# Regrouping the expert stage from units (0, 1, 2) and (3) to two equal pairs, with new start times for both groups in the static plan

A Trainium2 kernel in raw Bass, reviewed for correctness before it was run.

## The reference

~~~python
import numpy as np
import jax
import jax.numpy as jnp
def _softmax(x, axis=-1):
    return jax.nn.softmax(x, axis=axis)
def _gelu(x):
    return jax.nn.gelu(x, approximate=True)
def _silu(x):
    return jax.nn.silu(x)
def _sigmoid(x):
    return jax.nn.sigmoid(x)
def _layernorm(x, axis=-1, eps=1e-05):
    m = jnp.mean(x, axis=axis, keepdims=True)
    v = jnp.var(x, axis=axis, keepdims=True)
    return (x - m) / jnp.sqrt(v + eps)
def _scatter_add(tgt, idx, src, axis=0):
    return tgt.at[idx].add(src)
def _segment_sum(src, seg, n):
    return jax.ops.segment_sum(src, seg, n)
kernel_name = 'mk_audio_tower_d1_tok_audfeat512_r4_99af03'
def setup_inputs(seed: int=0):
    np.random.seed(seed)
    _w = jnp.asarray
    def _rec_inputs():
        import jax
        import jax.numpy as jnp
        _rk = jax.random.key(seed)
        x = -0.000392918 + 0.999932 * jax.random.normal(jax.random.fold_in(_rk, 1), (8, 256, 128), jnp.float32)
        return x
    x = _rec_inputs()
    def _L0_tok_setup():
        import jax, jax.numpy as jnp
        import numpy as np
        B, T, D, H = (8, 1024, 128, 128)
        def _linear_params(key, d_in, d_out):
            k1, k2 = jax.random.split(key)
            bound = 1.0 / np.sqrt(d_in)
            W = jax.random.uniform(k1, (d_in, d_out), jnp.float32, -bound, bound)
            b = jax.random.uniform(k2, (d_out,), jnp.float32, -bound, bound)
            return (W, b)
        def _log_g(z):
            return jnp.where(z >= 0, jnp.log(jax.nn.relu(z) + 0.5), -jax.nn.softplus(-z))
        key = jax.random.key(seed)
        kx, kf, ki, kh = jax.random.split(key, 4)
        x = jax.random.normal(kx, (B, T, D), dtype=jnp.float32)
        Wf, bf = _linear_params(kf, D, H)
        Wi, bi = _linear_params(ki, D, H)
        Wh, bh = _linear_params(kh, D, H)
        return {'x': x, 'Wf': Wf, 'bf': bf, 'Wi': Wi, 'bi': bi, 'Wh': Wh, 'bh': bh}
    _L0_tok_all = _L0_tok_setup()
    _L0_tok_in = {k: v for k, v in _L0_tok_all.items() if k in ('Wf', 'bf', 'Wi', 'bi', 'Wh', 'bh')}
    del _L0_tok_all
    def _L0_attn_setup():
        import jax, jax.numpy as jnp
        import numpy as np
        NUM_HEADS = 8
        key = jax.random.key(seed)
        k1, k2, k3 = jax.random.split(key, 3)
        B, N, C = (4, 512, 128)
        x = jax.random.normal(k1, (B, N, C), dtype=jnp.float32)
        q_w = jax.random.normal(k2, (C, C), dtype=jnp.float32) * 0.02
        kv_w = jax.random.normal(k3, (2 * C, C), dtype=jnp.float32) * 0.02
        return {'x': x, 'q_w': q_w, 'kv_w': kv_w}
    _L0_attn_all = _L0_attn_setup()
    _L0_attn_in = {k: v for k, v in _L0_attn_all.items() if k in ('q_w', 'kv_w')}
    del _L0_attn_all
    def _L0_ffn_setup():
        import jax, jax.numpy as jnp
        import numpy as np
        B, S, D = (4, 512, 128)
        I = 96
        E = 16
        K = 2
        def _inv_softplus(v):
            return float(np.log(np.expm1(v)))
        def swiglu5(h, alpha, gate_scale, up_shift, gate_clamp_raw, up_clamp_raw):
            gate_clamp = jax.nn.softplus(gate_clamp_raw)
            up_clamp = jax.nn.softplus(up_clamp_raw)
            g = jnp.clip(h[..., ::2], -gate_clamp, gate_clamp)
            u = jnp.clip(h[..., 1::2], -up_clamp, up_clamp)
            return g * jax.nn.sigmoid(g * alpha) * gate_scale * (u + up_shift)
        key = jax.random.key(seed)
        ks = jax.random.split(key, 10)
        std = 0.02
        raw = _inv_softplus(7.0)
        act = jnp.array([1.702, 1.0, 1.0, raw, raw], dtype=jnp.float32)
        return {'x': jax.random.normal(ks[0], (B, S, D), dtype=jnp.float32), 'gate_w': jax.random.normal(ks[1], (D, E), dtype=jnp.float32) * 0.01, 'gate_b': jnp.zeros((E,), dtype=jnp.float32), 'shared_w1': jax.random.normal(ks[2], (D, 2 * I), dtype=jnp.float32) * std, 'shared_b1': jnp.zeros((2 * I,), dtype=jnp.float32), 'shared_w2': jax.random.normal(ks[3], (I, D), dtype=jnp.float32) * std, 'shared_b2': jnp.zeros((D,), dtype=jnp.float32), 'shared_act': act, 'expert_w1': jax.random.normal(ks[4], (E, D, 2 * I), dtype=jnp.float32) * std, 'expert_b1': jnp.zeros((E, 2 * I), dtype=jnp.float32), 'expert_w2': jax.random.normal(ks[5], (E, I, D), dtype=jnp.float32) * std, 'expert_b2': jnp.zeros((E, D), dtype=jnp.float32), 'expert_act': jnp.tile(act[None, :], (E, 1))}
    _L0_ffn_all = _L0_ffn_setup()
    _L0_ffn_in = {k: v for k, v in _L0_ffn_all.items() if k in ('gate_w', 'gate_b', 'shared_w1', 'shared_b1', 'shared_w2', 'shared_b2', 'shared_act', 'expert_w1', 'expert_b1', 'expert_w2', 'expert_b2', 'expert_act')}
    del _L0_ffn_all
    return {'x': x, 'L0_tok_Wf': _L0_tok_in['Wf'], 'L0_tok_bf': _L0_tok_in['bf'], 'L0_tok_Wi': _L0_tok_in['Wi'], 'L0_tok_bi': _L0_tok_in['bi'], 'L0_tok_Wh': _L0_tok_in['Wh'], 'L0_tok_bh': _L0_tok_in['bh'], 'L0_attn_q_w': _L0_attn_in['q_w'], 'L0_attn_kv_w': _L0_attn_in['kv_w'], 'L0_ffn_gate_w': _L0_ffn_in['gate_w'], 'L0_ffn_gate_b': _L0_ffn_in['gate_b'], 'L0_ffn_shared_w1': _L0_ffn_in['shared_w1'], 'L0_ffn_shared_b1': _L0_ffn_in['shared_b1'], 'L0_ffn_shared_w2': _L0_ffn_in['shared_w2'], 'L0_ffn_shared_b2': _L0_ffn_in['shared_b2'], 'L0_ffn_shared_act': _L0_ffn_in['shared_act'], 'L0_ffn_expert_w1': _L0_ffn_in['expert_w1'], 'L0_ffn_expert_b1': _L0_ffn_in['expert_b1'], 'L0_ffn_expert_w2': _L0_ffn_in['expert_w2'], 'L0_ffn_expert_b2': _L0_ffn_in['expert_b2'], 'L0_ffn_expert_act': _L0_ffn_in['expert_act']}
def reference(x, L0_tok_Wf, L0_tok_bf, L0_tok_Wi, L0_tok_bi, L0_tok_Wh, L0_tok_bh, L0_attn_q_w, L0_attn_kv_w, L0_ffn_gate_w, L0_ffn_gate_b, L0_ffn_shared_w1, L0_ffn_shared_b1, L0_ffn_shared_w2, L0_ffn_shared_b2, L0_ffn_shared_act, L0_ffn_expert_w1, L0_ffn_expert_b1, L0_ffn_expert_w2, L0_ffn_expert_b2, L0_ffn_expert_act):
    import jax
    import jax.numpy as jnp
    def _L0_tok_ref(x, Wf, bf, Wi, bi, Wh, bh):
        import jax, jax.numpy as jnp
        import numpy as np
        B, T, D, H = (8, 1024, 128, 128)
        def _linear_params(key, d_in, d_out):
            k1, k2 = jax.random.split(key)
            bound = 1.0 / np.sqrt(d_in)
            W = jax.random.uniform(k1, (d_in, d_out), jnp.float32, -bound, bound)
            b = jax.random.uniform(k2, (d_out,), jnp.float32, -bound, bound)
            return (W, b)
        def _log_g(z):
            return jnp.where(z >= 0, jnp.log(jax.nn.relu(z) + 0.5), -jax.nn.softplus(-z))
        b, t, h = (x.shape[0], x.shape[1], Wf.shape[1])
        zf = x @ Wf + bf
        zi = x @ Wi + bi
        zh = x @ Wh + bh
        diff = jax.nn.softplus(-zf) - jax.nn.softplus(-zi)
        log_f = -jax.nn.softplus(diff)
        log_i = -jax.nn.softplus(-diff)
        log_h0 = jnp.full((b, 1, h), jnp.log(jnp.float32(0.5)), dtype=x.dtype)
        log_tilde_h = _log_g(zh)
        log_val = jnp.concatenate([log_h0, log_i + log_tilde_h], axis=1)
        a_star = jnp.concatenate([jnp.zeros((b, 1, h), dtype=x.dtype), log_f], axis=1)
        log_h = a_star + jax.lax.cumlogsumexp(log_val - a_star, axis=1)
        return jnp.exp(log_h)
    def _L0_attn_ref(x, q_w, kv_w):
        import jax, jax.numpy as jnp
        import numpy as np
        NUM_HEADS = 8
        B, N, C = x.shape
        H = NUM_HEADS
        D = C // H
        halfB = B // 2
        q = (x @ q_w.T).reshape(B, N, H, D)
        kv = (x @ kv_w.T).reshape(B, N, 2, H, D)
        k, v = (kv[:, :, 0], kv[:, :, 1])
        k = jnp.concatenate([k[halfB:], k[:halfB]], axis=0)
        v = jnp.concatenate([v[halfB:], v[:halfB]], axis=0)
        scores = jnp.einsum('bnhd,bmhd->bhnm', q, k) / jnp.sqrt(jnp.float32(C))
        prob = jax.nn.softmax(scores, axis=-1)
        out = jnp.einsum('bhnm,bmhd->bndh', prob, v).reshape(B, N, C)
        return out
    def _L0_ffn_ref(x, gate_w, gate_b, shared_w1, shared_b1, shared_w2, shared_b2, shared_act, expert_w1, expert_b1, expert_w2, expert_b2, expert_act):
        import jax, jax.numpy as jnp
        import numpy as np
        B, S, D = (4, 512, 128)
        I = 96
        E = 16
        K = 2
        def _inv_softplus(v):
            return float(np.log(np.expm1(v)))
        def swiglu5(h, alpha, gate_scale, up_shift, gate_clamp_raw, up_clamp_raw):
            gate_clamp = jax.nn.softplus(gate_clamp_raw)
            up_clamp = jax.nn.softplus(up_clamp_raw)
            g = jnp.clip(h[..., ::2], -gate_clamp, gate_clamp)
            u = jnp.clip(h[..., 1::2], -up_clamp, up_clamp)
            return g * jax.nn.sigmoid(g * alpha) * gate_scale * (u + up_shift)
        shape = x.shape
        xf = x.reshape(-1, shape[-1])
        h = xf @ shared_w1 + shared_b1
        t = swiglu5(h, shared_act[0], shared_act[1], shared_act[2], shared_act[3], shared_act[4])
        z = t @ shared_w2 + shared_b2
        gate_logits = xf @ gate_w + gate_b
        gate_probs = jax.nn.softmax(gate_logits, -1)
        w, idx = jax.lax.top_k(gate_probs, K)
        w = w / jnp.sum(w, axis=-1, keepdims=True)
        cw = jnp.sum(jax.nn.one_hot(idx, E, dtype=xf.dtype) * w[..., None], axis=1)
        he = jnp.einsum('nd,edh->enh', xf, expert_w1) + expert_b1[:, None, :]
        a = expert_act
        te = swiglu5(he, a[:, 0, None, None], a[:, 1, None, None], a[:, 2, None, None], a[:, 3, None, None], a[:, 4, None, None])
        oe = jnp.einsum('enh,ehd->end', te, expert_w2) + expert_b2[:, None, :]
        y = jnp.einsum('ne,end->nd', cw, oe)
        return (y + z).reshape(shape)
    h = _L0_tok_ref(x, L0_tok_Wf, L0_tok_bf, L0_tok_Wi, L0_tok_bi, L0_tok_Wh, L0_tok_bh)
    h = h + _L0_attn_ref(_layernorm(h, axis=-1), L0_attn_q_w, L0_attn_kv_w)
    h = h + _L0_ffn_ref(_layernorm(h, axis=-1), L0_ffn_gate_w, L0_ffn_gate_b, L0_ffn_shared_w1, L0_ffn_shared_b1, L0_ffn_shared_w2, L0_ffn_shared_b2, L0_ffn_shared_act, L0_ffn_expert_w1, L0_ffn_expert_b1, L0_ffn_expert_w2, L0_ffn_expert_b2, L0_ffn_expert_act)
    return h
_drawn_inputs = setup_inputs
def setup_inputs(seed=0):
    import zlib
    import numpy as np
    out = dict(_drawn_inputs(seed))
    spreads = {'L0_ffn_gate_b': (0.0, 0.8),
     'L0_ffn_shared_b1': (0.0, 0.8),
     'L0_ffn_shared_b2': (0.0, 0.8),
     'L0_ffn_expert_b1': (0.0, 0.8),
     'L0_ffn_expert_b2': (0.0, 0.8)}
    factors = {'L0_tok_bf': 3.504,
     'L0_tok_bi': 4.863,
     'L0_attn_q_w': 8.0,
     'L0_attn_kv_w': 8.0,
     'L0_ffn_gate_w': 8.0,
     'L0_ffn_shared_w1': 8.0,
     'L0_ffn_shared_w2': 8.0,
     'L0_ffn_shared_act': 8.0,
     'L0_ffn_expert_w1': 8.0,
     'L0_ffn_expert_w2': 8.0,
     'L0_ffn_expert_act': 8.0}
    for name, (base, spread) in spreads.items():
        noise = np.random.default_rng([zlib.crc32(name.encode()), seed]).standard_normal(out[name].shape)
        drawn = base * np.exp(spread * noise) if base else spread * noise
        out[name] = jnp.asarray(drawn.astype(out[name].dtype))
    for name, factor in factors.items():
        out[name] = (out[name] * factor).astype(out[name].dtype)
    return out
~~~

## The kernel before

This version passed the check below.

Parts that the change does not touch are left out, as marked.

~~~python
from contextlib import ExitStack
import numpy as np
import concourse.bass as bass
from concourse import mybir
F32 = mybir.dt.float32
F32R = mybir.dt.float32r
BF16 = mybir.dt.bfloat16
I32 = mybir.dt.int32
U32 = mybir.dt.uint32
ALU = mybir.AluOpType
ACT = mybir.ActivationFunctionType
AX_X = mybir.AxisListType.X
P = 128
B, T, D = 8, 256, 128
N = T + 1
W = N + 1
UNITS = B // 2
H, DH = 8, 16
PAIRS = H // 2
E, I = 16, 96
TOPK = 2
CH = 5
SCORE_SCALE = float(D) ** -0.5
EPS = 1e-5
SET_EXP_LN = 6
SET_EXP_TANH = 0
GROUPS = ((0, 1, 2), (3,))
SLOTS = P
QUAD = 4
def blocks_of(group):
    chosen = TOPK * 2 * N * len(group)
    blocks = (chosen - E) // SLOTS + E
    return -(-blocks // QUAD) * QUAD
NB = [blocks_of(g) for g in GROUPS]
NBMAX = max(NB)
QUADS = [n // QUAD for n in NB]
QUAD0 = [sum(QUADS[:g]) for g in range(len(GROUPS))]
GROUP_OF = {u: g for g, units in enumerate(GROUPS) for u in units}
NWR, NXS, NXT, NF, NYS, NGT = 3, 3, 2, 2, 2, 4
WCOLS = 2 * I + P
PAR = ("GHI", "GLO", "UHI", "ULO", "HA", "WSC")
NPAR = len(PAR)
GHI, GLO, UHI, ULO, HA, WSC = range(NPAR)
CONSTS = {}
_at = 0
for _name, _n in (("wtok", 3 * P), ("btok", 3), ("cmat", P), ("omat", P), ("wq", P), ("wk", P), ("wv", P),
                  ("ident", P), ("ones32", 64), ("mask8", P), ("maskp", 2), ("hot", H), ("gate_w", E),
                  ("gate_b", E), ("iota5", CH * E), ("order", P), ("thr", 17), ("iotab", NBMAX), ("eidx", 1),
                  ("tri", P), ("ones", P), ("below", 3 * E), ("below128", E), ("wsh", WCOLS), ("bias", WCOLS),
                  ("shared", 1), ("upshift", 1), ("ptab", 5), ("psh", 5)):
    CONSTS[_name] = (_at, _at + _n)
    _at += _n
NCONST = _at
NFIRST = CONSTS["wq"][0]
KR = 96
NSLOT = 4
LOW = 64
STAGES = {
    "T": [("token", t, k) for k, t in enumerate((0.0, 2.0, 4.0, 8.0, 11.0, 14.0, 17.0, 20.0, 23.0, 26.0))],
    "A": [("center", 0.0, 1), ("variance", 2.0, 1), ("scale", 5.0, 1), ("project", 7.0)]
    + [("max", 18.0 + 0.75 * (8 * s + 4 * c + t) + 1.5 * s, s, c, t) for s in range(2) for c in range(2) for t in range(PAIRS)]
    + [(n, 24.6 + d + 9.0 * s, s) for s in range(2) for n, d in (("mlast", 0.0), ("mtop", 0.6), ("plast", 1.2))],
    "B": [("value", 0.0)]
    + [("st", 1.0 + 0.75 * (8 * s + 4 * c + t) + 3.0 * s, s, c, t) for s in range(2) for c in range(2) for t in range(PAIRS)]
    + [(n, 7.5 + d + 9.0 * s, s) for s in range(2) for n, d in (("pv", 0.0), ("norm", 2.0))]
    + [("center", 20.0, 2), ("variance", 21.5, 2), ("scale", 23.5, 2), ("gate", 25.0), ("route", 26.0, 0),
       ("xrow", 26.5), ("route", 27.0, 1), ("shared", 28.0), ("route", 28.5, 2), ("sact", 30.0), ("zrow", 34.0)],
}
STARTS = {"T": (0.0, 32.0, 70.0, 112.0), "A": (31.0, 68.0, 110.0, 150.0), "B": (72.0, 112.0, 152.0, 190.0)}
GROUP_START = (181.0, 227.0)
QUAD_START = (216.0, 258.5)
def group_pieces(g):
    chunks = CH * len(GROUPS[g])
    out = [("count", 0.0, g), ("blocks", 0.3, g), ("begin", 0.6, g), ("taken", 0.9, g), ("place", 1.0, g), ("select", 1.2, g)]
    out += [("scatter", 2.0 + 1.0 * i, g, i // 2, i % 2) for i in range(2 * chunks)]
    begin = QUAD_START[g] - GROUP_START[g]
    pace = 4.2
    for q in range(QUADS[g]):
        out += [("weights", begin - 8.0 + pace * q, g, q), ("load", begin - 4.0 + pace * q, g, q),
                ("turn", begin + pace * q, g, q), ("up", begin + 1.0 + pace * q, g, q),
                ("down", begin + 5.2 + pace * q, g, q)]
    end = begin + 5.0 + pace * QUADS[g]
    out += [("gather", end + 1.6 * i, g, i) for i in range(chunks)]
    out += [("combine", end + 3.0 + 1.6 * i, g, i) for i in range(chunks)]
    return out
def plan():
    at = []
    for stage, pieces in STAGES.items():
        for u in range(UNITS):
            at += [(STARTS[stage][u] + when, name, u, *rest) for name, when, *rest in pieces]
    for g in range(len(GROUPS)):
        at += [(GROUP_START[g] + when, name, *rest) for name, when, *rest in group_pieces(g)]
    return [piece for _, *piece in sorted(at, key=lambda x: x[0])]
SLOTS_OF = {"max": ("max",), "mlast": ("mlast",), "plast": ("plast",), "st": ("st",), "pv": ("pv",),
            "center": ("cent",), "variance": ("var",), "scale": ("xc",), "project": ("q", "k"),
            "value": ("v0", "v1"), "gate": ("gate",), "xrow": ("xrow",), "shared": ("sg", "su"), "zrow": ("zrow",),
            "count": ("count", "place"), "begin": ("begin",), "select": ("select",), "turn": ("turn",), "up": ("up",),
            "down": ("down",)}
def slot_uses(pieces):
    uses = []
    for piece, *numbers in pieces:
        names = SLOTS_OF.get(piece, ())
        if piece == "token" and numbers[1] == 0:
            names, numbers = ("zf", "zi", "zh"), numbers[:1]
        uses += [(n, *numbers) for n in names]
    return uses
PLAN = plan()
USES = {name: n for n, name in enumerate(slot_uses(PLAN))}
def build(nc, x_in, consts_in, wcat_in, spill, xs_out, ys_out, out):
    ctx = ExitStack()
    with ctx:
        def sb(name, shape, dt=F32):
            return ctx.enter_context(nc.sbuf_tensor(name, shape, dt))
        def sem(name):
            return ctx.enter_context(nc.semaphore(name))
        cst = sb("cst", [P, NCONST])
        one = sb("one", [P, 1])
        eps = sb("eps", [P, 1])
        credit = sb("credit", [P, 1])
        arena = sb("arena", [P, 18 * 512])
        _used = [0]
        def part(*shape):
            n = int(np.prod(shape))
            a, _used[0] = _used[0], _used[0] + n
            names = "abcd"[:len(shape)]
            sizes = dict(zip(names, shape))
            return arena[:, a:a + n].rearrange(f"p ({' '.join(names)}) -> p {' '.join(names)}", **sizes)
        xt = part(2, T)
        zs = part(3, 2, T)
        earg = zs
        fexp = part(2, T)
        zmin = part(3, 2, T)
        zpos = part(2, T)
        zabs = part(2, 2, T)
        dlog = part(2, T)
        wlog = part(2, T)
        drel = part(2, T)
        half = part(2, T)
        gate = part(2, T)
        state = part(2, T)
        rmax = sb("rmax", [P, 2, N])
        _used[0] = 0
        xturn = part(NXT, QUAD, P)
        gq = part(NF, QUAD, P)
        uq = part(NF, QUAD, P)
        tq = part(NF, QUAD, P)
        ysb = part(NYS, QUAD, P)
        gat = part(NGT, TOPK, P)
        xs = part(NXS, QUAD, P)
        h1 = sb("h1", [P, 3, 2, W])
        xn1 = sb("xn1", [P, 2, W])
        stat1 = sb("stat1", [P, 2, W])
        qhl = sb("qhl", [P, 2, 2, W], F32R)
        khl = sb("khl", [P, 2, 2, W], F32R)
        qh, ql, kh, kl = qhl[:, 0], qhl[:, 1], khl[:, 0], khl[:, 1]
        qs = [sb(f"qs{i}", [KR + H, 2, PAIRS, W], F32R) for i in range(2)]
        ks = [sb(f"ks{i}", [KR + H, 2, PAIRS, 2, W], F32R) for i in range(2)]
        vpad = sb("vpad", [P, 2, 2, H, 32])
        vlast = sb("vlast", [P, 2, P])
        bq = sb("bq", [KR, 2, 4 * P + 8], F32R)
        bk = sb("bk", [KR + H, 2, 4 * P + 8], F32R)
        mx = sb("mx", [P, 2, 2, H])
        mxl = sb("mxl", [P, 2])
        pt = sb("pt", [P, 2, H, W])
        pl = sb("pl", [P, 2, W])
        rden = sb("rden", [P, W])
        h2n = sb("h2n", [P, 2, W])
        xn2 = sb("xn2", [P, 2, W])
        stat2 = sb("stat2", [P, 2, W])
        chunks_all = CH * UNITS
        gl = sb("gl", [P, CH, E])
        top = sb("top", [P, CH, 8])
        tix = sb("tix", [P, CH, 8], U32)
        rest = sb("rest", [P, CH, E])
        tix2 = sb("tix2", [P, CH, 8], U32)
        tixf = sb("tixf", [P, TOPK, CH])
        oh = sb("oh", [P, TOPK, chunks_all, E], BF16)
        both = sb("both", [P, chunks_all, 3, E], BF16)
        gm = sb("gm", [P, 3, CH])
        wts = sb("wts", [P, TOPK, chunks_all])
        prod = sb("prod", [P, TOPK, CH * 3, E])
        slotf = sb("slotf", [P, TOPK, CH * 3])
        sidx = sb("sidx", [P, TOPK, chunks_all], I32)
        cb = sb("cb", [P, 2 * P + 4 * E], BF16)
        tri, ones_b = cb[:, 0:P], cb[:, P:2 * P]
        below, below128 = cb[:, 2 * P:2 * P + 3 * E], cb[:, 2 * P + 3 * E:]
        junk = sb("junk", [P, 17])
        blk = sb("blk", [P, 1], BF16)
        endb = sb("endb", [P, 1])
        inb = sb("inb", [P, NBMAX])
        oht = sb("oht", [P, len(GROUPS), NBMAX], F32R)
        ohs = sb("ohs", [P, 2], F32R)
        elist = sb("elist", [P, len(GROUPS), NBMAX], I32)
        bpar = sb("bpar", [P, len(GROUPS), NPAR, NBMAX])
        tab = sb("tab", [P, 2, 5])
        clt = sb("clt", [P, 3, 2, 2])
        ptab = sb("ptab", [P, 2, NPAR])
        bhl = sb("bhl", [P, WCOLS], F32R)
        xrow = sb("xrow", [P, chunks_all, P])
        zrow = sb("zrow", [P, chunks_all, P])
        sgb = sb("sgb", [P, 2, W])
        sub = sb("sub", [P, 2, W])
        stb = sb("stb", [P, 2, W])
        wr = sb("wr", [P, NWR, QUAD, WCOLS])
        slot_mem = [ctx.enter_context(nc.psum_tensor(f"slot{i}", [P, 2, 512], F32)) for i in range(NSLOT)]
        def const(name):
            a, b = CONSTS[name]
            return cst[:, a:b]
        ident = const("ident")
        full = [sem(f"psum_full{i}") for i in range(NSLOT)]
        free = [sem(f"psum_free{i}") for i in range(NSLOT)]
        s_first, s_const = sem("first_loaded"), sem("const_loaded")
        s_x, s_out = sem("x_loaded"), sem("out_stored")
        s_init, s_clear, s_hot = sem("constants_set"), sem("tiles_cleared"), sem("hot_rows_written")
        s_zero, s_blank, s_ks = sem("tiles_zeroed"), sem("slots_blanked"), sem("keys_cleared")
        s_seta, s_setd = sem("act_setup"), sem("dve_setup")
        s_wr = [sem(f"weights{i}") for i in range(NWR)]
        s_xs = [sem(f"slots_loaded{i}") for i in range(NXS)]
        s_ys = [sem(f"slots_stored{i}") for i in range(NYS)]
        s_gt = [sem(f"gathered{i}") for i in range(NGT)]
        s_sc = [sem(f"scattered{i}") for i in range(len(GROUPS))]
        names = ("zmin zpos zabs ef ti tm dlog wlog rmax half drel rfac gfac dec trm rar fin ed eq er "
                 "efin rg rr den term state rec es h1 rs1 rs2 qh kh vpad spill_q spill_k stack bq bk nm "
                 "nml rden h2n gl top tix rest tixf oh both gd gexp gw xrow sth sgg ste zrow end oht "
                 "prod slotf sidx bpar gclip th gg te mix comb").split()
        S = {n: sem("r_" + n) for n in names}
        block = ctx.enter_context(nc.Block())
        def ge(eng, name, value):
            if value > 0:
                eng.wait_ge(S[name] if isinstance(name, str) else name, value)
        def slot(*name):
            return slot_mem[USES[name] % NSLOT]
        def take(eng, *name):
            ge(eng, free[USES[name] % NSLOT], USES[name] // NSLOT)
        def filled(eng, *name):
            eng.wait_ge(full[USES[name] % NSLOT], USES[name] // NSLOT + 1)
        def released(eng, *name):
            eng.wait_ge(free[USES[name] % NSLOT], USES[name] // NSLOT + 1)
        def fill(instr, *name):
            instr.then_inc(full[USES[name] % NSLOT], 1)
        def release(instr, *name):
            instr.then_inc(free[USES[name] % NSLOT], 1)
        def run(pieces):
            for piece, *numbers in PLAN:
                if piece in pieces:
                    pieces[piece](*numbers)
        x_units = x_in.rearrange("p (u s t) -> u p s t", u=UNITS, s=2)
        out_units = out.rearrange("(s u) n c -> u s n c", s=2)
        NSTACK = 9
        SETUP = 9
        INIT = 4
        ZEROED = 6
        def chunk(u, k):
            return CH * u + k
        def rows(k):
            return 2 if k == CH - 1 else P
        def tokens(tile, k):
            if k == CH - 1:
                return tile[:, :, N - 1]
            s, c = divmod(k, 2)
            return tile[:, s, c * P:(c + 1) * P]
        def first_unit(g):
            return GROUPS[g][0]
        def group_chunks(g):
            return CH * len(GROUPS[g])
        def quad(n):
            g = max(g for g in range(len(GROUPS)) if QUAD0[g] <= n)
            return g, n - QUAD0[g]
        @block.sync
        def _(sp):
            sp.dma_start(xt, x_units[0]).then_inc(s_x, 16)
# ... lines 272 to 274 left out
            blank = vpad[:, :, :, :, :].rearrange("p a b h x -> p (a b h x)")
            for g in range(len(GROUPS)):
                n = NB[g] * SLOTS * P // P // 1024
                sp.dma_start(xs_out[g].rearrange("(p m) f -> p (m f)", p=P).rearrange("p (m f) -> p m f", m=n),
# ... lines 279 to 329 left out
            def combine(g, i):
                u, k = GROUPS[g][i // CH], i % CH
                dst = out_units[u]
                if k in (1, 3):
# ... lines 334 to 379 left out
        def _(pool):
# ... lines 381 to 391 left out
            def scatter(g, i, k):
                u, c = GROUPS[g][i // CH], i % CH
                n = chunk(u, c)
                if (i, k) == (0, 0):
                    pool.wait_ge(s_blank, 16 * len(GROUPS))
                    ge(pool, "sidx", g + 1)
                    ge(pool, "xrow", GROUPS[g][-1] + 1)
                    for v in GROUPS[g]:
                        released(pool, "xrow", v)
                g_.indirect_dma_start(out=xs_out[g], out_offset=bass.IndirectOffsetOnAxis(
                    ap=sidx[0:rows(c), k, n:n + 1], axis=0), in_=xrow[0:rows(c), n, :], in_offset=None).then_inc(s_sc[g], 16)
            def gather(g, i):
                u, c = GROUPS[g][i // CH], i % CH
                n = chunk(u, c)
                if i == 0:
# ... lines 407 to 417 left out
        def _(act):
# ... lines 419 to 478 left out
            def value(u):
                if u == 0:
                    act.wait_ge(s_blank, 16 * len(GROUPS))
                ge(act, "h2n", 2 * u)
                for s in range(2):
# ... lines 484 to 573 left out
        def _(dve):
# ... lines 575 to 788 left out
            def combine(g, i):
                u, c = GROUPS[g][i // CH], i % CH
                n, r = chunk(u, c), rows(c)
                dve.wait_ge(s_gt[n % NGT], 32 * (n // NGT + 1))
# ... lines 793 to 843 left out
        def _(pe):
# ... lines 845 to 979 left out
            def count(g):
                n, m = chunk(first_unit(g), 0), group_chunks(g)
                take(pe, "count", g)
                ge(pe, "both", GROUPS[g][-1] + 1)
                for c in range(m):
                    last = mm(slot("count", g)[0:3 * E, 0, 0:1], both[:, n + c, :, :].rearrange("p r e -> p (r e)"),
# ... lines 986 to 1045 left out
def layout(inputs):
# ... lines 1047 to 1071 left out
    iota5 = np.repeat(np.tile(np.arange(E, dtype=np.float32), CH)[None], P, axis=0)
# ... lines 1073 to 1090 left out
    parts = {
# ... lines 1092 to 1099 left out
        "ones": np.ones((P, P), np.float32), "below": np.tile(lower, 3), "below128": lower * np.float32(SLOTS),
# ... lines 1101 to 1106 left out
def kernel(**inputs):
# ... lines 1108 to 1111 left out
    args = [nc.dram_tensor(k, a.shape, mybir.dt.from_np(a.dtype), kind="ExternalInput").ap() for k, a in arrays.items()]
    out = nc.dram_tensor("out", (B, N, D), F32, kind="ExternalOutput").ap()
    spill = nc.dram_tensor("spill", (UNITS, 4, P, 2, W), F32, kind="Internal").ap()
    xs = [nc.dram_tensor(f"xs{g}", (n * SLOTS, D), F32, kind="Internal").ap() for g, n in enumerate(NB)]
    ys = [nc.dram_tensor(f"ys{g}", (n * SLOTS, D), F32, kind="Internal").ap() for g, n in enumerate(NB)]
# ... lines 1117 to 1120 left out
~~~

## The change

The four units are split into two equal expert groups, so that routing, scatter and expert matmuls of units 0 and 1 can start while units 2 and 3 are still in attention. Group 0 moves from 181 to 141 on the plan's time line and its first quad from 216 to 166. Group 1 starts at 217, with quads from 242. Block counts, quad counts and PSUM slot numbers are derived from `GROUPS` and the sorted plan, so only the three tables change.

~~~diff
--- before.py
+++ after.py
@@ -23,9 +23,9 @@
 SCORE_SCALE = float(D) ** -0.5
 EPS = 1e-5
 SET_EXP_LN = 6
 SET_EXP_TANH = 0
-GROUPS = ((0, 1, 2), (3,))
+GROUPS = ((0, 1), (2, 3))
 SLOTS = P
 QUAD = 4
 def blocks_of(group):
     chosen = TOPK * 2 * N * len(group)
@@ -66,10 +66,10 @@
     + [("center", 20.0, 2), ("variance", 21.5, 2), ("scale", 23.5, 2), ("gate", 25.0), ("route", 26.0, 0),
        ("xrow", 26.5), ("route", 27.0, 1), ("shared", 28.0), ("route", 28.5, 2), ("sact", 30.0), ("zrow", 34.0)],
 }
 STARTS = {"T": (0.0, 32.0, 70.0, 112.0), "A": (31.0, 68.0, 110.0, 150.0), "B": (72.0, 112.0, 152.0, 190.0)}
-GROUP_START = (181.0, 227.0)
-QUAD_START = (216.0, 258.5)
+GROUP_START = (141.0, 217.0)
+QUAD_START = (166.0, 242.0)
 def group_pieces(g):
     chunks = CH * len(GROUPS[g])
     out = [("count", 0.0, g), ("blocks", 0.3, g), ("begin", 0.6, g), ("taken", 0.9, g), ("place", 1.0, g), ("select", 1.2, g)]
     out += [("scatter", 2.0 + 1.0 * i, g, i // 2, i % 2) for i in range(2 * chunks)]
~~~

## The check

The check is the build for the chip, then a run in the instruction-level simulator with its race detector on. The run must end, and the outputs must be finite and agree with the reference within bounds. The ways it can end:

A. it passes
B. a data race: two accesses to the same memory (SBUF, PSUM or DRAM) that nothing orders, a PSUM bank conflict among them
C. a semaphore race: a wait that different increments can meet, or an increment or clear that is not ordered with a wait and can change what the wait sees
D. deadlock or hang: instructions wait on each other for ever, whether the build finds the cycle, the simulator stops, or the run times out
E. NaN or inf turns up in an output or on the way
F. wrong values: finite, but they differ from the reference by more than the check allows
G. a read of memory that was never written or still holds another tile's data, or an access out of bounds
H. the build refuses the kernel: no space, an operand or instruction that the hardware rules do not allow, or a check of the builder such as low-precision accumulation
I. the chip stops the program with an error

## The review, before the run

**Sizes.** `blocks_of` for two units gives chosen = 2056, 2040 // 128 + 16 = 31, rounded to 32. So NB = [32, 32], QUADS = [8, 8], QUAD0 = [0, 8] and NBMAX = 32 (it was 40).
- The blanking DMA uses n = 32 * 128 // 1024 = 4, exact against the 1024 columns of `vpad`.
- `prod` and `slotf` are sized for 15 chunks and now need 10. The old group 1 already used only 5.
- `oh`, `both`, `wts` and `sidx` are indexed over all 20 chunks.

**Semaphore totals.** Gathers still visit chunks 0..19 in order, so `32 * (n // NGT + 1)` on `s_gt[n % NGT]` holds. The `both`, `xrow` and `sidx` waits in the visible lines derive from `GROUPS[g][-1] + 1` or `g + 1`. The four `free` and `full` counters follow `USES`.

**Arena aliasing.** `xs` covers columns 6144..7679, over `wlog`, `drel` and `half`. The last token piece of unit 3 is at 138. Group 0's place and select are at 142, and its first load is at 162 behind the scatters. On the vector queue the slot indices come after the token work, so this looks ordered. Not every token wait is visible.

**Start of group 0.** B(1) starts at 112 and A(2) at 110. The old neighbours were B(2) at 152 and A(3) at 150, so moving the group from 181 to 141 keeps the same local order. `route(1, 2)` is at 140.5, before count.

**PSUM slot ring.** This deserves the least trust. Slots are dealt in plan order, `slot_mem[USES[name] % NSLOT]` with NSLOT = 4, and every engine walks the same `PLAN`. A slot that stays held across pieces tolerates at most three uses before the piece that releases it.

The long holder is `pv`. PE fills it at 7.5 + 9s. It is consumed two units later in `norm`, where `rden` and `h2n` are formed from PSUM, which is vector work.

The old plan fits exactly:
- Unit 2, s = 1: pv at 168.5 and norm at 170.5, with A(3) max pieces at 168.75, 169.5 and 170.25 between them. That is three uses.
- Unit 0: pv at 88.5, max at 89.0, 89.75 and 90.5, then norm at 90.5. The stable sort puts the A piece first, so again three uses.

The new plan puts group 0's first quads inside A(3) and B(2). `turn(0, 1)` lands at 141 + 25 + 4.2 = 170.2. The uses become:
- n: pv(2, 1) at 168.5
- n+1: max at 168.75
- n+2: max at 169.5
- n+3: turn(0, 1) at 170.2
- n+4: max(3, 0, 0, 3) at 170.25
- then norm(2, 1) at 170.5

Use n+4 falls on pv's slot. PE's `take` for that max waits for pv to be released, which the vector engine does in `norm`. In its own program the vector engine meets max(3, 0, 0, 3) first. There `filled` waits for the matmul PE has not issued. Each waits for the other, and neither queue can step past. The vector max and norm bodies are not shown. A free-axis max out of PSUM and a reciprocal both belong to that engine, though, and the exact three-use spacing of the old plan supports this reading.

**Start of group 1.** B(3) starts at 190, so `route(3, 1)` is at 217.0, count(1) at 217.0 (later by the stable tie), blocks(1) at 217.3 and `route(3, 2)` at 218.5. PE's count waits with `ge(pe, "both", GROUPS[g][-1] + 1)`. If `both` is signalled in the third route piece, the vector engine stops in blocks(1) before reaching it. That would be a second cycle. If it is signalled in the second piece, route(3, 1) at 217.0 comes before blocks(1) at 217.3 on the vector engine, which just saves it.

**Other checks.** gate(2) at 177 to route at 178 has one use between. shared(2) at 180 to sact at 182 has one max between. Both are safe. Numerics and dtypes are unchanged, and the capacity bound is still the worst case for 16 experts.

Chances: A 0.14, B 0.04, C 0.02, D 0.72, E 0.01, F 0.03, G 0.02, H 0.02, I 0.00.

Forecast: D.

## The result

The version deadlocked.

~~~text
DeadlockException: Deadlock detected!
simulate(): machine quiescent with 23 timeline(s) still parked — deadlock:
  core 0 I-1299: parked on SemWait { wait: SyncWait { sync_type: semaphore, id: 126, ant_name: Some("slots_stored0"), wait_mode: sem_ge_imm, wait_value: Some(64), wait_reg: None }, receive_overhead_ns: 8 }
  core 0 I-1863: parked on SemWait { wait: SyncWait { sync_type: semaphore, id: 100, ant_name: Some("psum_full0"), wait_mode: sem_ge_imm, wait_value: Some(46), wait_reg: None }, receive_overhead_ns: 8 }
  core 0 I-1865: parked on DeviceAcquire { device: Engine { engine: Activation, component: WAIT_STAGE }, role: OTHER, parts: DeviceParts { mask: 65535, mode: 0 } }
  core 0 I-1867: parked on DeviceAcquire { device: Engine { engine: Activation, component: WAIT_STAGE }, role: OTHER, parts: DeviceParts { mask: 65535, mode: 0 } }
  core 0 I-1869: parked on DeviceAcquire { device: Engine { engine: Activation, component: WAIT_STAGE }, role: OTHER, parts: DeviceParts { mask: 65535, mode: 0 } }
  core 0 I-1871: parked on DeviceAcquire { device: Engine { engine: Activation, component: WAIT_STAGE }, role: OTHER, parts: DeviceParts { mask: 65535, mode: 0 } }
  core 0 I-1873: parked on DeviceAcquire { device: Engine { engine: Activation, component: WAIT_STAGE }, role: OTHER, parts: DeviceParts { mask: 65535, mode: 0 } }
  core 0 I-1874: parked on DeviceAcquire { device: Engine { engine: Activation, component: WAIT_STAGE }, role: OTHER, parts: DeviceParts { mask: 65535, mode: 0 } }
  core 0 I-1876: parked on DeviceAcquire { device: Engine { engine: Activation, component: WAIT_STAGE }, role: OTHER, parts: DeviceParts { mask: 65535, mode: 0 } }
  core 0 I-1878: parked on DeviceAcquire { device: Engine { engine: Activation, component: WAIT_STAGE }, role: OTHER, parts: DeviceParts { mask: 65535, mode: 0 } }
  core 0 I-2764: parked on SemWait { wait: SyncWait { sync_type: semaphore, id: 102, ant_name: Some("psum_full2"), wait_mode: sem_ge_imm, wait_value: Some(45), wait_reg: None }, receive_overhead_ns: 7 }
  core 0 I-2767: parked on DeviceAcquire { device: Engine { engine: DVE, component: WAIT_STAGE }, role: OTHER, parts: DeviceParts { mask: 65535, mode: 0 } }
  core 0 I-312: parked on SemWait { wait: SyncWait { sync_type: semaphore, id: 100, ant_name: Some("psum_full0"), wait_mode: sem_ge_imm, wait_value: Some(46), wait_reg: None }, receive_overhead_ns: 0 }
  core 0 I-4311: parked on DeviceAcquire { device: Engine { engine: PE, component: WAIT_STAGE }, role: OTHER, parts: DeviceParts { mask: 65535, mode: 0 } }
[cut]
~~~

## The repair

A later version passed the same check. Against the failing version:

~~~diff
--- before.py
+++ after.py
@@ -56,25 +56,25 @@
 NSLOT = 4
 LOW = 64
 STAGES = {
     "T": [("token", t, k) for k, t in enumerate((0.0, 2.0, 4.0, 8.0, 11.0, 14.0, 17.0, 20.0, 23.0, 26.0))],
     "A": [("center", 0.0, 1), ("variance", 2.0, 1), ("scale", 5.0, 1), ("project", 7.0)]
     + [("max", 18.0 + 0.75 * (8 * s + 4 * c + t) + 1.5 * s, s, c, t) for s in range(2) for c in range(2) for t in range(PAIRS)]
     + [(n, 24.6 + d + 9.0 * s, s) for s in range(2) for n, d in (("mlast", 0.0), ("mtop", 0.6), ("plast", 1.2))],
     "B": [("value", 0.0)]
     + [("st", 1.0 + 0.75 * (8 * s + 4 * c + t) + 3.0 * s, s, c, t) for s in range(2) for c in range(2) for t in range(PAIRS)]
-    + [(n, 7.5 + d + 9.0 * s, s) for s in range(2) for n, d in (("pv", 0.0), ("norm", 2.0))]
+    + [(n, 7.5 + d + 9.0 * s, s) for s in range(2) for n, d in (("pv", 0.0), ("norm", 1.0))]
     + [("center", 20.0, 2), ("variance", 21.5, 2), ("scale", 23.5, 2), ("gate", 25.0), ("route", 26.0, 0),
        ("xrow", 26.5), ("route", 27.0, 1), ("shared", 28.0), ("route", 28.5, 2), ("sact", 30.0), ("zrow", 34.0)],
 }
 STARTS = {"T": (0.0, 32.0, 70.0, 112.0), "A": (31.0, 68.0, 110.0, 150.0), "B": (72.0, 112.0, 152.0, 190.0)}
 GROUP_START = (141.0, 217.0)
-QUAD_START = (166.0, 242.0)
+QUAD_START = (167.0, 243.0)
 def group_pieces(g):
     chunks = CH * len(GROUPS[g])
     out = [("count", 0.0, g), ("blocks", 0.3, g), ("begin", 0.6, g), ("taken", 0.9, g), ("place", 1.0, g), ("select", 1.2, g)]
     out += [("scatter", 2.0 + 1.0 * i, g, i // 2, i % 2) for i in range(2 * chunks)]
     begin = QUAD_START[g] - GROUP_START[g]
     pace = 4.2
     for q in range(QUADS[g]):
         out += [("weights", begin - 8.0 + pace * q, g, q), ("load", begin - 4.0 + pace * q, g, q),
                 ("turn", begin + pace * q, g, q), ("up", begin + 1.0 + pace * q, g, q),
~~~

## Which parts matter

Each of these was run through the same check:

- only the part of the repair at lines 65 to 65 (from `+ [(n, 7.5 + d + 9.0 * s, s) for s in range(2) for n, d in (("pv", 0.0`) of the failing version: passed the check
- only the part of the repair at lines 71 to 71 (from `QUAD_START = (166.0, 242.0)`) of the failing version: passed the check

## Why

**The fault.** `QUAD_START = (166.0, 242.0)` puts one more PSUM slot use between a `pv` piece and the `norm` piece that follows it. With `NSLOT = 4`, slots are dealt round-robin in plan order, and `run` walks the same `PLAN`.

Plan order around the stall, with use numbers counted from zero:

| Piece | Time | Use | Slot |
|---|---|---|---|
| pv(2, 1) | 168.5 | 174 | 2 |
| max(3, 0, 0, 1) | 168.75 | 175 | 3 |
| max(3, 0, 0, 2) | 169.5 | 176 | 0 |
| turn(0, 1) | 170.2 | 177 | 1 |
| max(3, 0, 0, 3) | 170.25 | 178 | 2 |
| norm(2, 1) | 170.5 | none | |
| max(3, 0, 1, 0) | 171.0 | 179 | 3 |
| down(0, 0) | 171.2 | 180 | 0 |

The count rests on these sums. The three finished A stages give 75 uses and the two finished B stages give 56. The four token stages give 12, and count, begin and select of group 0 give 4. That is 147 before time 150. Another 27 uses come between there and pv(2, 1). At 171.2, down(0, 0) and up(0, 1) tie, and the stable sort keeps down first.

**The cycle.**
- In code order the holder, pv(2, 1), comes first, then max(3, 0, 0, 3), then norm(2, 1).
- PE's `take` for use 178 needs `psum_free2` at 178 // 4 = 44. That count is reached only when use 174 is released.
- The release belongs to norm(2, 1), which lies behind max(3, 0, 0, 3) in the vector queue.
- There the vector engine waits for `psum_full2` at 44 + 1 = 45, which PE cannot raise.

**The tool's message.** I-2764 is parked on `psum_full2` with `wait_value: Some(45)`, and I-2767 is held on the DVE wait stage. I-1863 waits for `psum_full0` at 46, which is use 180, down(0, 0), a use behind PE's blocked one. The `slots_stored0` wait for 64 fits four stores of 16 for group 0's eight quads over `NYS` = 2 buffers. It follows from the stall.

**The repair.** Each line passed alone, so either suffices.
- `("norm", 1.0)` moves norm(2, 1) to 169.5. Only two uses follow pv before it, because the A piece at 169.5 sorts first. That leaves one spare.
- `QUAD_START = (167.0, 243.0)` moves turn(0, 1) to 171.2, past norm. Three uses remain, exactly what four slots allow, with no spare.

Both remove the cycle by changing the order of the plan, so they cure it for this plan. Neither adds a check against another table edit bringing it back. By the count, the 242 to 243 half plays no part: group 1's quads start after unit 3's B pieces end at 224. It was not run separately. `GROUPS` and `GROUP_START` stay as changed in the passing versions.

**Not settled.** The bodies of `pv`, `max` and `norm` are left out, and PE's own wait is cut from the message. The release of pv by the vector engine is inferred from the match of both wait values and from the two single-line runs.

## On a chip

A chip would hang too: the cycle is made of the kernel's own semaphore waits, and nothing in it comes from a checker rule. The Trainium skill's PSUM page says VectorE's queue is strict FIFO and matmuls start in program order, and its page on debugging hangs names an unsatisfiable set of semaphore waits as a usual cause. A run on a chip was not shown.

## The review in hindsight

The forecast D was right, and the cause was named to the piece. The deciding step was converting the group-relative time into plan time, "`turn(0, 1)` lands at 141 + 25 + 4.2 = 170.2", and then counting that max(3, 0, 0, 3) falls on pv's slot before norm.

Its relative count n to n+4 agrees with the absolute one. Use 174 is pv and use 178 is the max piece, and the message's `psum_full2` value of 45 fits.

The second suspicion did not hold. "That would be a second cycle" concerned count(1) and route(3, 2) around 217. The passing versions keep `GROUP_START = (141.0, 217.0)`, so that order causes no deadlock. The review stated this only conditionally, and the route body is left out.

One rule is a little too strict. "tolerates at most three uses before the piece that releases it" is the right count to make, but a fourth use need not deadlock: the cycle closes when the release depends, directly or through another engine, on that use or on later work of the filling engine. Here it does, since the fourth use is a max piece that the vector engine awaits.

## What to carry to other kernels

When a static plan deals PSUM slots round-robin, a change of start times can be a change of slot order. For each slot held across pieces, count the uses between fill and release with absolute plan times, over all stages that can overlap there. With S slots, S − 1 uses in between are the limit if the release depends, directly or through another engine, on the next use of that slot or on later work of the filling engine. An old plan that sits exactly at the limit has no room for one inserted use.
